# A change to a kernel

A Trainium2 kernel in raw Bass. Each change is traced through the code before it is run; then its result is given, and at the end why.

## The inputs

From the reference program:

~~~python
kernel_name = 'mk_vit_tower_d2_tok_img1024_r4_3e6fa6'
~~~

The reference program's inputs, by name, type and shape:

~~~text
x: float32 [16, 3, 112, 112]
L0_tok_W: float32 [256, 768]
L0_attn_Wq: float32 [256, 256]
L0_attn_Wk: float32 [256, 256]
L0_attn_Wv: float32 [256, 256]
L0_attn_Wb: float32 [256, 4]
L0_attn_conv_q: float32 [4, 256]
L0_attn_conv_k: float32 [4, 256]
L0_attn_conv_v: float32 [4, 256]
L0_attn_g_rms: float32 [64]
L0_attn_Wo: float32 [256, 256]
L0_attn_ln_g: float32 [256]
L0_attn_ln_b: float32 [256]
L0_ffn_wr: float32 [256, 8]
L0_ffn_br: float32 [8]
L0_ffn_w1: float32 [8, 256, 1024]
L0_ffn_b1: float32 [8, 1024]
L0_ffn_w2: float32 [8, 1024, 256]
L0_ffn_b2: float32 [8, 256]
L1_attn_norm_in_w: float32 [256]
L1_attn_conv_w: float32 [256, 1, 4]
L1_attn_conv_b: float32 [256]
L1_attn_q_w: float32 [256, 1024]
L1_attn_k_w: float32 [256, 1024]
L1_attn_v_w: float32 [256, 1024]
L1_attn_out_w: float32 [1024, 256]
L1_attn_alpha_w: float32 [256, 1024]
L1_attn_alpha_b: float32 [1024]
L1_attn_beta_w: float32 [256, 16]
L1_attn_beta_b: float32 [16]
L1_attn_head_norm_w: float32 [16, 64]
L1_attn_u1_w: float32 [256, 64]
L1_attn_u1_b: float32 [64]
L1_attn_u2_w: float32 [64, 256]
L1_attn_u2_b: float32 [256]
L1_attn_ff_norm_w: float32 [256]
L1_attn_ff_w1: float32 [256, 1024]
L1_attn_ff_w3: float32 [256, 1024]
L1_attn_ff_w2: float32 [1024, 256]
L1_ffn_w1: float32 [1024, 256]
L1_ffn_b1: float32 [1024]
L1_ffn_w2: float32 [256, 1024]
L1_ffn_b2: float32 [256]
~~~

## The kernel

This version passes the check below. Parts that the changes do not touch are left out, as marked.

~~~python
import concourse.bass as bass
from concourse import mybir
from contextlib import ExitStack
F32 = mybir.dt.float32
BF16 = mybir.dt.bfloat16
I32 = mybir.dt.int32
ALU = mybir.AluOpType
ACT = mybir.ActivationFunctionType
AX = mybir.AxisListType
P = 128
B, T, TP = 16, 49, 64
D, KT = 256, 2
BP, HB = B // 2, B // 2
# ... lines 14 to 16 left out
H0, H1, DH = 4, 16, 64
# ... lines 18 to 23 left out
for _name, _n in (("convq", 8), ("convk", 8), ("convv", 8), ("g_rms", 1), ("ln_g", 2), ("ln_b", 2),
# ... lines 25 to 40 left out
def tower(nc, patches, tok_w, qkv0_w, wo0, small_w, moe_w1, moe_w2, moe_b1, moe_b2, rows, params, consts, masks,
          qka_w, v_w, out_w, u2_w, ff_w13, ff_w2, ffn_w1, ffn_w2, out):
    ctx = ExitStack()
    with ctx:
        def sb(name, cols, dt=F32):
            return ctx.enter_context(nc.sbuf_tensor(name, [P, cols], dt))
        def sem(name):
            return ctx.enter_context(nc.semaphore(name))
        par = sb("par", NPAR)
        con = sb("con", NCON)
        msk = sb("msk", NMASK, I32)
        small = sb("small", 2 * (4 + 8 + 16 + 64))
        u2 = sb("u2", D)
        row = sb("row", 8 + 16)
        H = sb("H", KT * B * TP)[:, :].rearrange("p (k b t) -> p k b t", k=KT, b=B)
        X = sb("X", KT * B * TP)[:, :].rearrange("p (k b t) -> p k b t", k=KT, b=B)
        Y = sb("Y", KT * B * TP)[:, :].rearrange("p (k b t) -> p k b t", k=KT, b=B)
        work = sb("work", 4 * B * TP)
        WK = work[:, :].rearrange("p (s b t) -> p s b t", s=4, b=B)
        XC, SQ = WK[:, 0:2], WK[:, 2:4]
        sd = sb("sd", 2 * HN)[:, :].rearrange("p (n b t) -> p n b t", n=2, b=HB)
        ss = sb("ss", B * TP)[:, :].rearrange("p (b t) -> p b t", b=B)
        sys_cols = sb("sys_cols", 2 * 2 * 2 * BL)[:, :].rearrange("p (k c t) -> p k c t", k=2, c=2)
        root = sb("root", 2 * P)
        inv_k, beta_k, beta_2, q_eps, y_var = [sb(x, P) for x in ("inv_k", "beta_k", "beta_2", "q_eps", "y_var")]
        beta_tok = sb("beta_tok", P)
        sc = sb("sc", 7 * BP * E)[:, :].rearrange("p (s b e) -> p s b e", s=7, b=BP)
        scm = sb("scm", 6 * BP)[:, :].rearrange("p (s b) -> p s b", s=6)
        cmp = sb("cmp", NT * E)
        place = sb("place", 2 * BP + NT, I32)
# ... lines 71 to 74 left out
        arena = sb("arena", AR)
# ... lines 76 to 78 left out
        PS = ctx.enter_context(nc.psum_tensor("PS", [P, 8, 512], F32))
        def bank(i, p=slice(0, P)):
# ... lines 81 to 104 left out
        D0 = at(8288, H0 * BP * DH).rearrange("p (h b v) -> p h b v", h=H0, b=BP)
# ... lines 106 to 118 left out
        YG = at(8288, BP * D).rearrange("p (b n) -> p b n", b=BP)
        NW = 4
        MW = [at(o, 4096) for o in (24608, 28704, 10400, 14496)]
        MW1 = [w[:, 0:2048].rearrange("p (k n) -> p k n", k=KT) for w in MW]
        MW2 = [w[:, 2048:4096].rearrange("p (f n) -> p f n", f=FT) for w in MW]
        MB1 = [at(18592 + 8 * i, 8) for i in range(NW)]
        MB2 = [at(18592 + 8 * NW + D * i, D) for i in range(NW)]
        ZR = at(24608, NT * D)
        A1 = at(0, H1 * BP * T).rearrange("p (h b t) -> p h b t", h=H1, b=BP)
        PT1 = at(6272, H1 * BP * T).rearrange("p (h b t) -> p h b t", h=H1, b=BP)
        W1 = at(12544, BP * H1 * DH).rearrange("p (b n) -> p b n", b=BP)
        OT1 = at(0, FT * B * T).rearrange("p (k b t) -> p k b t", k=FT, b=B)
        S0 = 12544 + 8192
        NS1, TS1, TX1 = at(S0, BL * 4 * BL), at(S0 + 2500, BL * 4 * BL), at(S0 + 5000, BL * P)
        U1 = at(S0 + 8200, H1 * BP * T).rearrange("p (h b t) -> p h b t", h=H1, b=BP)
        D1 = at(S0, H1 * BP * DH).rearrange("p (h b v) -> p h b v", h=H1, b=BP)
        XP1 = at(S0, KT * B * 52).rearrange("p (k b t) -> p k b t", k=KT, b=B)
        big = B * TP
        QB = [at(S0 + i * big, big).rearrange("p (b t) -> p b t", b=B) for i in range(2)]
        KB = [at(S0 + (2 + i) * big, big).rearrange("p (b t) -> p b t", b=B) for i in range(2)]
        PB = [at(S0 + (4 + i) * big, big).rearrange("p (b t) -> p b t", b=B) for i in range(2)]
        SB = at(S0 + 6 * big, big).rearrange("p (b t) -> p b t", b=B)
        KI = [at(S0 + (7 + i) * big, big).rearrange("p (b t) -> p b t", b=B) for i in range(2)]
        MV = [at(S0 + 9 * big + i * 768, 768).rearrange("p (b c s) -> p b c s", b=B, c=2) for i in range(2)]
        VW = at(S0 + 10752, KT * 1024).rearrange("p (k n) -> p k n", k=KT)
        OW = at(S0 + 8200 + 6272, FT * D).rearrange("p (f n) -> p f n", f=FT)
        GW = [at(S0 + 12800 + i * KT * 3 * P, KT * 3 * P).rearrange("p (k c n) -> p k c n", k=KT, c=3) for i in range(2)]
        FW13 = at(S0, KT * 2 * 1024).rearrange("p (k c n) -> p k c n", k=KT, c=2)
        FW2 = at(S0 + 4096, FT * D).rearrange("p (f n) -> p f n", f=FT)
        LW1 = at(6272, KT * 1024).rearrange("p (k n) -> p k n", k=KT)
        LW2 = at(6272 + 2048, FT * D)
        LQ = at(6272 + 4096, FT * D // 2).bitcast(BF16).rearrange("p (f n) -> p f n", f=FT)
# ... lines 151 to 162 stand in the diff
            count, centres = 0, 0
            def __init__(self, src, dst, eps, center=True):
                self.src, self.dst, self.eps, self.center = src, dst, eps, center
# ... lines 166 to 172 stand in the diff
                        for k in range(KT):
# ... lines 174 to 179 stand in the diff
                        m = nc.tensor.matmul(bank(2 + n), c("mean"), half(SQ[:, k], n),
                                             start=(k == 0), stop=(k == KT - 1))
                    m.then_inc(self.s["var_summed"], 1)
            def act(self, act, wait=None):
                if wait is not None:
                    wait(act)
                for n in range(2):
                    if self.center:
                        act.wait_ge(self.s["centred"], self.vc + n + 1)
                    nc.scalar.activation(half(SQ, n), half(XC if self.center else self.src, n),
                                         ACT.Square).then_inc(self.s["squared"], 1)
                for n in range(2):
                    act.wait_ge(self.s["var_summed"], self.v + n + 1)
                    nc.scalar.activation(sd[:, n], bank(2 + n), ACT.Sqrt,
                                         bias=c(self.eps)).then_inc(self.s["rooted"], 1)
            def dve_center(self, dve):
                if self.center:
                    for n in range(2):
                        dve.wait_ge(self.s["mean_summed"], self.vc + n + 1)
                        nc.vector.tensor_tensor(half(XC, n), half(self.src, n), over(bank(n), KT),
                                                ALU.subtract).then_inc(self.s["centred"], 1)
            def dve_invert(self, dve, n):
                dve.wait_ge(self.s["rooted"], self.v + n + 1)
                nc.vector.reciprocal(sd[:, n], sd[:, n]).then_inc(self.s["inverted"], 1)
                dve.wait_ge(self.s["inverted"], self.v + n + 1)
            def dve(self, dve):
                self.dve_center(dve)
                for n in range(2):
                    self.dve_invert(dve, n)
                    nc.vector.tensor_tensor(half(self.dst, n), half(XC, n), over(sd[:, n], KT),
                                            ALU.mult).then_inc(self.s["done"], 1)
# ... lines 211 to 239 left out
        class Delta:
            s = {n: sem("delta_" + n) for n in (
# ... lines 242 to 264 left out
            def wait(self, eng, name, value):
                eng.wait_ge(self.s[name], self.before.get(name, 0) + value)
# ... lines 267 to 269 left out
            def pool(self, pool):
# ... lines 271 to 286 left out
                for h in range(self.nh):
                    self.wait(pool, "z_kept", 2 * (h + 1))
                    w = self.W[:, :, h * DH:(h + 1) * DH]
# ... lines 290 to 371 left out
                            PS[:, g % 4, r * S:(r + 1) * S],
                            self.TXf[:, (4 * g + r) * P:(4 * g + r + 1) * P], c("ident")[0:S, 0:S])
                    m.then_inc(self.s["turned_out"], 1)
            def act_roots(self, act):
                S = self.S
                self.wait(act, "sums_turned", 1)
                for i in range(2):
                    nc.scalar.activation(
                        root[:, i * S:(i + 1) * S].rearrange("p (h b) -> p b h", h=self.nh),
                        PS[:, 4, 0:BP * 32].rearrange("p (b k h) -> p b k h", b=BP, k=2)[:, :, i, 0:self.nh],
                        ACT.Sqrt, bias=self.root_bias).then_inc(self.s["rooted"], 1)
            def act_out(self, act):
                S = self.S
                for g in range(self.NGO):
                    self.wait(act, "turned_out", g + 1)
                    for k, name in enumerate(("first", "second")):
                        n = min(4, (BL, T - BL)[k] - 4 * g)
                        if n > 0:
                            m = nc.scalar.activation(
                                self.Um[:, :, k * BL + 4 * g:k * BL + 4 * g + n],
                                PS[:, g % 4, 0:n * S].rearrange("p (r s) -> p s r", r=n),
                                ACT.Copy, scale=c(name))
                            m.then_inc(self.s["u_kept"], 1)
            NU = 2 * NGO - 1
            def part(self, cc, n=T):
                return slice(TP * cc, TP * cc + n)
            def pe_apply(self, pe):
                self.wait(pe, "u_kept", self.NU)
                for i in range(self.nh + 3):
                    h = i
                    if h < self.nh:
                        for cc in range(2):
# ... lines 404 to 409 stand in the diff
                            m.then_inc(self.s["d1_mm"], 1)
                    h = i - 1
                    if 0 <= h < self.nh:
                        for cc in range(2):
# ... lines 414 to 419 stand in the diff
                                                     self.D[self.part(cc, BL), h, b, :], start=True, stop=True)
                            m.then_inc(self.s["z_mm"], 1)
                    h = i - 3
# ... lines 423 to 433 stand in the diff
                def outputs(h):
                    for cc in range(2):
                        self.wait(pe, f"delta{cc}", h + 1)
                        if h:
                            self.wait(pe, f"out{cc}", h)
                        r = self.part(cc)
                        for b in range(BP):
                            m = nc.tensor.matmul(PS[r, cc, b * DH:(b + 1) * DH],
                                                 self.PT[r, h, b, :], self.D[r, h, b, :], start=True, stop=True)
                        m.then_inc(self.s["out_mm"], 1)
                def turn(j):
                    self.wait(pe, "y_done", j + 1)
                    for q_ in range(2):
                        if j:
                            self.wait(pe, "y_kept", 2 * (j - 1) + q_ + 1)
                        for b in range(4):
                            m = nc.tensor.transpose(PS[:, 2 + q_, b * P:(b + 1) * P],
                                                    self.W[:, 4 * q_ + b, j * P:(j + 1) * P], c("ident"))
                        m.then_inc(self.s["y_turned"], 1)
                def project(f):
                    self.wait(pe, "y_kept", 2 * (f + 1))
                    for u in range(4):
                        m = nc.tensor.matmul(bank(4 + u), self.OW[:, f, (u // 2) * P:(u // 2 + 1) * P],
                                             half(self.OT[:, f], u % 2), start=(f == 0), stop=(f == n - 1))
                    m.then_inc(self.s["proj_mm"], 1)
                n = self.nh // 2
                self.wait(pe, "delta0", self.nh)
                self.wait(pe, "delta1", self.nh)
                for g in range(n + 3):
                    if g < n:
                        outputs(2 * g)
                    if 0 <= g - 2 < n:
                        turn(g - 2)
                    if g < n:
                        outputs(2 * g + 1)
                    if g >= 3:
                        project(g - 3)
            def y(self, g):
                return self.W[:, :, g * P:(g + 1) * P].rearrange("p b (h v) -> p b h v", h=2)
            def squares(self, g):
                return work[:, (g % 4) * big:(g % 4 + 1) * big]
            def sums(self, x, g):
                return x[:, g * 2 * BP:(g + 1) * 2 * BP].rearrange("p (h b) -> p b h", h=2)
            def keep_out(self, eng, op, cc, g):
                for h in (2 * g, 2 * g + 1):
                    self.wait(eng, "out_mm", 2 * h + cc + 1)
                    op(self.W[self.part(cc), :, h * DH:(h + 1) * DH],
                       PS[self.part(cc), cc, :].rearrange("p (b v) -> p b v", b=BP)).then_inc(self.s[f"out{cc}"], 1)
# ... lines 482 to 488 stand in the diff
                    if i < self.nh:
                        for cc in range(2):
                            self.wait(act, "d1_mm", 2 * i + cc + 1)
                            nc.scalar.activation(
                                self.D[self.part(cc, BL), i],
                                PS[self.part(cc, BL), cc, :].rearrange("p (b v) -> p b v", b=BP),
                                ACT.Copy).then_inc(self.s["d1_kept"], 1)
                    if i >= 3:
                        self.keep_delta(act, lambda o, i: nc.scalar.activation(o, i, ACT.Copy), 0, i - 3)
                n = self.nh // 2
                for g in range(n + 2):
                    if g < n:
                        self.keep_out(act, lambda o, i: nc.scalar.activation(o, i, ACT.Copy), 0, g)
                        self.wait(act, "out0", 2 * g + 2)
                        self.wait(act, "out1", 2 * g + 2)
                        if g >= 4:
                            self.wait(act, "y_step", 2 * (g - 4) + 1)
                        nc.scalar.activation(self.squares(g).rearrange("p (b n) -> p b n", b=BP),
                                             self.W[:, :, g * P:(g + 1) * P], ACT.Square) \
                            .then_inc(self.s["squared"], 1)
                    if 1 <= g <= n:
                        self.wait(act, "y_step", 2 * (g - 1) + 2)
                        v = y_var[:, (g - 1) * 2 * BP:g * 2 * BP]
                        nc.scalar.activation(v, v, ACT.Sqrt).then_inc(self.s["y_rooted"], 1)
                    if g >= 2:
                        for q_ in range(2):
                            self.wait(act, "y_turned", 2 * (g - 2) + q_ + 1)
                            nc.scalar.activation(
                                self.OT[:, g - 2, 8 * q_:8 * q_ + 8, :],
                                PS[:, 2 + q_, :].rearrange("p (b t) -> p b t", t=TP)[:, :, 0:T],
                                ACT.Copy, scale=self.gain(g - 2)).then_inc(self.s["y_kept"], 1)
            def dve_apply(self, dve):
                for i in range(1, self.nh + 3):
                    h = i - 1
                    if h < self.nh:
                        for cc in range(2):
# ... lines 525 to 527 left out
                            r = self.part(cc)
                            nc.vector.tensor_tensor(
                                self.ZT[h % 2][r], PS[r, 2 + cc, :].rearrange("p (b v) -> p b v", b=BP),
                                beta_2[r, h * BP:(h + 1) * BP].unsqueeze(2).broadcast_to([T, BP, DH]),
# ... lines 532 to 535 left out
                for g in range(n + 1):
                    if g < n:
# ... lines 538 to 543 left out
                        nc.vector.scalar_tensor_tensor(v, v, 1.0 / DH, self.sums(q_eps, g), ALU.mult, ALU.add) \
                            .then_inc(self.s["y_step"], 1)
                    if g:
# ... lines 547 to 552 left out
                        nc.vector.tensor_tensor(y, y, self.sums(y_var, j).unsqueeze(3).broadcast_to([P, BP, 2, DH]),
                                                ALU.mult).then_inc(self.s["y_done"], 1)
        tok_mm, tok_kept = sem("tok_mm"), sem("tok_kept")
        ln_a = Norm(H, X, "eps5")
        proj0, proj0_kept = sem("proj0"), sem("proj0_kept")
        beta0_mm, beta0_kept = sem("beta0_mm"), sem("beta0_kept")
        conv0, silu0 = sem("conv0"), sem("silu0")
        qk_sq, qk_sum, qk_done = [sem("qk0_" + x) for x in ("squared", "summed", "kept")]
        v0_turned, v0_kept = sem("v0_turned"), sem("v0_kept")
        pairs0_mm, pairs0_kept = sem("pairs0_mm"), sem("pairs0_kept")
        delta0 = Delta(None, H0, A0, PT0, W0, U0, D0, OT0, NS0, TS0, TX0, c("eps6"), None, 1e-5,
                       lambda j: pcol("g_rms"), WO0)
        wo_kept = sem("wo_kept")
        ln_b = Norm(Y, Y, "eps5")
        aff, res0 = sem("ln_affine"), sem("residual0")
        ln_c = Norm(H, X, "eps5")
        sc_mm, sc_step, ranks_mm, x_turned, x_kept, cleared, scattered = [sem("route_" + x) for x in (
            "scores", "step", "ranks", "turned", "x_kept", "cleared", "scattered")]
        stored = [sem(f"answers_stored{i}") for i in range(2)]
        xs_loaded = [sem(f"rows_loaded{i}") for i in range(3)]
        xt_mm, xt_kept, up_mm, gelu, down_mm, y_kept, gathered, y_turned, moe_res = [
            sem("moe_" + x) for x in ("rows_turned", "rows_kept", "up", "gelu", "down", "kept",
                                      "gathered", "turned", "res")]
        ln_d = Norm(H, X, "eps5")
        rms_in = Norm(X, None, "eps6", center=False)
        cvw, conv1, silu1 = sem("conv1_in"), sem("conv1"), sem("silu1")
        b1_mm, b1_kept, v1_mm, v1_kept = sem("beta1_mm"), sem("beta1_kept"), sem("v1_mm"), sem("v1_kept")
        g_mm, g_kept, g_sq, g_sum, g_norm = [sem("g_" + x) for x in ("mm", "kept", "squared", "summed", "added")]
        lv_mm, lv_kept, lv_dec, lv_kd, lv_qd = [sem("level_" + x) for x in ("mm", "kept", "decays", "k", "q")]
        dg_mm = sem("diagonal_mm")
        delta1 = Delta(delta0, H1, A1, PT1, W1, U1, D1, OT1, NS1, TS1, TX1, 0.0, 1e-6, 1e-6,
                       lambda j: pcol("head_norm", j), OW)
        gate_mm, gate_act = sem("gate_mm"), sem("gate_act")
        ow_kept = sem("ow_kept")
        rms_ff = Norm(X, None, "eps6", center=False)
        rff = sem("rms_ff_out")
        ff_mm, ff_silu, ff_g, ff_down, ff_res = [sem("ff_" + x) for x in ("mm", "silu", "gated", "down", "res")]
        ln_e = Norm(H, X, "eps5")
        wq_step, l_mm, l_relu, l_q, l_quant, l_down, fin = [
            sem("ffn_" + x) for x in ("wq", "mm", "relu", "step", "quantized", "down", "fin")]
        def wait_on(s, v):
            return lambda eng: eng.wait_ge(s, v)
# ... lines 595 to 665 left out
        def _(sp):
# ... lines 667 to 717 left out
        def _(pool):
# ... lines 719 to 738 left out
            pool.wait_ge(moe_res, BP)
# ... lines 740 to 787 left out
        def _(act):
            act.wait_ge(loads["consts"], 96)
            for u in range(4):
                act.wait_ge(tok_mm, u + 1)
                nc.scalar.activation(half(H[:, u // 2], u % 2), bank(u), ACT.Copy).then_inc(tok_kept, 1)
            ln_a.act(act)
# ... lines 794 to 813 left out
            ln_b.act(act)
            ln_c.act(act)
# ... lines 816 to 827 left out
            ln_d.act(act)
            rms_in.act(act, wait_on(Norm.s["done"], ln_d.vc + 2))
# ... lines 830 to 849 left out
                        if g:
                            act.wait_ge(g_sum, 2 * g)
                        nc.scalar.activation(half(WK[:, cc], n), half(dst, n), ACT.Square).then_inc(g_sq, 1)
                    else:
                        nc.scalar.activation(half(dst, n), bank(u % 4), ACT.Sigmoid,
                                             bias=pcol("alpha_b", g)).then_inc(g_kept, 1)
            delta1.act_roots(act)
            for n in range(2):
                act.wait_ge(gate_mm, n + 1)
                nc.scalar.activation(sd[0:DH, n], bank(5 + n, slice(0, DH)), ACT.Silu,
                                     bias=pcol("u1_b", 0, slice(0, DH))).then_inc(gate_act, 1)
            for u in range(4):
                act.wait_ge(gate_mm, 3 + u)
                nc.scalar.activation(half(Y[:, u // 2], u % 2), bank(7), ACT.Sigmoid,
                                     bias=pcol("u2_b", u // 2)).then_inc(gate_act, 1)
            delta1.act_out(act)
            delta1.act_apply(act)
            rms_ff.act(act, wait_on(ow_kept, 8))
            for f in range(FT):
                for n in range(2):
                    act.wait_ge(ff_mm, 2 * f + n + 1)
                    if f >= 3:
                        act.wait_ge(ff_down, f - 2)
                    nc.scalar.activation(G1[:, f % 3, n * HN:(n + 1) * HN], PS[:, 4 + 2 * n, 0:HN], ACT.Silu) \
                        .then_inc(ff_silu, 1)
            ln_e.act(act)
            for f in range(FT):
                act.wait_ge(l_mm, f + 1)
                if f >= 2:
                    act.wait_ge(l_quant, f - 1)
                nc.scalar.activation(QT[:, f % 2].rearrange("p (n x) -> p n x", n=2),
                                     PS[:, 4 + 2 * (f % 2):6 + 2 * (f % 2), 0:HN], ACT.Relu,
# ... lines 882 to 887 stand in the diff
                m_, n = u // 2, u % 2
                for k in range(PK):
                    m = nc.tensor.matmul(PS[:, u, 0:HN], TW[:, k, m_ * P:(m_ + 1) * P], XP[:, k, n * HN:(n + 1) * HN],
# ... lines 891 to 897 stand in the diff
                pe.wait_ge(Norm.s["done"], ln_a.vc + n + 1)
                if u >= 4:
                    pe.wait_ge(proj0_kept, u - 3)
                for k in range(KT):
                    m = nc.tensor.matmul(bank(4 + u % 4), QW[:, k, j * P:(j + 1) * P], half(X[:, k], n),
                                         start=(k == 0), stop=(k == KT - 1))
                m.then_inc(proj0, 1)
            pe.wait_ge(zeroed, 9)
            for b in range(BP):
                for k in range(KT):
                    m = nc.tensor.matmul(PS[:, 0, b * H0:(b + 1) * H0],
                                         X[:, k, 2 * b:2 * b + 2].rearrange("p b t -> p (b t)"), wb0[:, k],
                                         start=(k == 0), stop=(k == KT - 1))
            m.then_inc(beta0_mm, 1)
            pe.wait_ge(proj0_kept, 12)
            for n in range(2):
                for j in range(4):
                    pe.wait_ge(qk_sq, j + 1)
                    m = nc.tensor.matmul(bank(4 + n, slice(0, 32)), pick(j // 2, j % 2), half(WK[:, j], n),
                                         start=(j == 0), stop=(j == 3))
                m.then_inc(qk_sum, 1)
            pe.wait_ge(silu0, 6)
            pe.wait_ge(beta0_kept, 1)
            for b in range(BP):
                if b >= 4:
                    pe.wait_ge(v0_kept, b - 3)
                for k in range(KT):
                    m = nc.tensor.transpose(PS[:, b % 4, k * P:(k + 1) * P],
                                            VF[:, k, 2 * b:2 * b + 2].rearrange("p b t -> p (b t)"), c("ident"))
                m.then_inc(v0_turned, 1)
            pe.wait_ge(qk_done, 2)
            pe.wait_ge(v0_kept, 8)
            for u in range(4):
                g, q_ = u // 2, u % 2
                if u >= 2:
                    pe.wait_ge(pairs0_kept, 2 * (u - 1))
                for hd in range(2):
                    r = slice(DH * hd, DH * hd + DH)
                    for b in range(8):
                        bb = 8 * q_ + b
                        m = nc.tensor.matmul(
                            PS[TP * (b % 2):TP * (b % 2) + TP, 2 * (u % 2) + hd,
                               (b // 2) * 2 * T:(b // 2 + 1) * 2 * T],
                            KQ[r, g, 0, bb, :], KQ[r, g, :, bb, 0:T], start=True, stop=True)
                m.then_inc(pairs0_mm, 1)
            pe.wait_ge(pairs0_kept, 8)
            delta0.pe_in(pe)
            delta0.wait(pe, "rows_in", delta0.NGI)
# ... lines 946 to 953 stand in the diff
                    nc.tensor.matmul(PS[:, 4, b * E:(b + 1) * E],
                                     X[:, k, 2 * b:2 * b + 2].rearrange("p b t -> p (b t)"), wr[:, k],
                                     start=(k == 0), stop=False)
                m = nc.tensor.matmul(PS[:, 4, b * E:(b + 1) * E], c("ones")[0:1], br_row, start=False, stop=True)
            m.then_inc(sc_mm, 1)
            for b in range(BP):
                if b >= 4:
                    pe.wait_ge(x_kept, b - 3)
                for k in range(KT):
                    m = nc.tensor.transpose(PS[:, b % 4, k * P:(k + 1) * P],
                                            X[:, k, 2 * b:2 * b + 2].rearrange("p b t -> p (b t)"), c("ident"))
                m.then_inc(x_turned, 1)
            pe.wait_ge(sc_step, 7)
            for i, name in enumerate(("upto_rows", "ones")):
                m = nc.tensor.matmul(PS[:, 5, i * BP * E:(i + 1) * BP * E], c(name),
                                     sc[:, 3].rearrange("p b e -> p (b e)"), start=True, stop=True)
            m.then_inc(ranks_mm, 1)
            pe.wait_ge(x_kept, BP)
            def turn(j):
                pe.wait_ge(xs_loaded[j % 3], 16 * (j // 3 + 1))
                if j >= 2:
                    pe.wait_ge(xt_kept, j - 1)
                for k in range(KT):
                    m = nc.tensor.transpose(PS[:, j % 2, k * P:(k + 1) * P], XS[:, j % 3, k * P:(k + 1) * P], c("ident"))
                m.then_inc(xt_mm, 1)
            def up(j):
                pe.wait_ge(w_loaded[j % NW], 64 * (j // NW + 1))
                pe.wait_ge(xt_kept, j + 1)
                if j >= 2:
                    pe.wait_ge(gelu, FT * (j - 1))
                for f in range(FT):
                    for k in range(KT):
                        m = nc.tensor.matmul(PS[:, 4 + 2 * (j % 2) + f // 4, (f % 4) * P:(f % 4 + 1) * P],
                                             MW1[j % NW][:, k, f * P:(f + 1) * P], XT[:, j % 2, k],
                                             start=(k == 0), stop=(k == KT - 1))
                    if f % 4 == 3:
                        m.then_inc(up_mm, 1)
            def down(j):
                if j >= 2:
                    pe.wait_ge(y_kept, j - 1)
                nc.tensor.matmul(PS[:, 2 + j % 2, 0:D], c("ones")[0:1], MB2[j % NW][0:1], start=True, stop=False)
                for f in range(FT):
                    pe.wait_ge(gelu, FT * j + f + 1)
                    m = nc.tensor.matmul(PS[:, 2 + j % 2, 0:D], G[:, j % 2, f], MW2[j % NW][:, f],
                                         start=False, stop=(f == FT - 1))
                m.then_inc(down_mm, 1)
            pe.wait_ge(sc_step, N_ROUTE)
            turn(0)
            for j in range(NT):
                up(j)
                if j + 1 < NT:
                    turn(j + 1)
                if j:
                    down(j - 1)
            down(NT - 1)
            pe.wait_ge(gathered, 16 * BP)
            for b in range(BP):
                if b >= 4:
                    pe.wait_ge(moe_res, b - 3)
# ... lines 1013 to 1020 stand in the diff
                    nc.tensor.matmul(PS[:, 0, b * H1:(b + 1) * H1],
                                     Y[:, k, 2 * b:2 * b + 2].rearrange("p b t -> p (b t)"), wb1[:, k],
                                     start=(k == 0), stop=False)
                m = nc.tensor.matmul(PS[:, 0, b * H1:(b + 1) * H1], c("ones")[0:1], bb_row, start=False, stop=True)
            m.then_inc(b1_mm, 1)
            pe.wait_ge(loads["v1"], 16)
            for u in range(2 * BP):
                b, n = u // 2, u % 2
                if u >= 4:
                    pe.wait_ge(v1_kept, u - 3)
                for k in range(KT):
                    m = nc.tensor.matmul(PS[:, 4 + u % 4, :], Y[:, k, 2 * b:2 * b + 2].rearrange("p b t -> p (b t)"),
                                         VW[:, k, n * 512:(n + 1) * 512], start=(k == 0), stop=(k == KT - 1))
                m.then_inc(v1_mm, 1)
            pe.wait_ge(b1_kept, 1)
            pe.wait_ge(v1_kept, 2 * BP)
            def project(g, us=range(6)):
                pe.wait_ge(g_loaded[g % 2], 16 * (g // 2 + 1))
                for u in us:
                    if g and u < 4:
                        pe.wait_ge(g_norm, 2 * g)
                    if u >= 4:
                        pe.wait_ge(g_kept, 6 * g + u - 3)
                    for k in range(KT):
                        m = nc.tensor.matmul(bank(u % 4), GW[g % 2][:, k, u // 2], half(Y[:, k], u % 2),
                                             start=(k == 0), stop=(k == KT - 1))
                    m.then_inc(g_mm, 1)
            def lengths(g, ns=range(2)):
                pe.wait_ge(g_kept, 6 * (g + 1))
                for n in ns:
                    for cc in range(2):
                        pe.wait_ge(g_sq, 4 * g + 2 * cc + n + 1)
# ... lines 1053 to 1055 left out
            def level(g, l, between):
# ... lines 1057 to 1063 left out
                for hd in range(2):
                    r = slice(DH * hd, DH * hd + DH)
# ... lines 1066 to 1073 left out
            def diagonal(g):
# ... lines 1075 to 1078 left out
                for hd in range(2):
                    r = slice(DH * hd, DH * hd + DH)
                    for b in range(B):
                        m = nc.tensor.matmul(
                            PS[TP * (b % 2):TP * (b % 2) + T, pb + hd, (b // 2) * T:(b // 2 + 1) * T],
                            KB[g % 2][r, b, 0:T], QB[g % 2][r, b, 0:T], start=True, stop=True)
                m.then_inc(dg_mm, 1)
            project(0)
            lengths(0)
            between = ((lambda g: project(g, (0,)), lambda g: project(g, (1,))),
                       (lambda g: project(g, (2,)), None),
                       (lambda g: project(g, (3,)), lambda g: project(g, (4,))),
                       (lambda g: project(g, (5,)), None),
                       (None, lambda g: lengths(g, (0,))),
                       (None, lambda g: lengths(g, (1,))))
            for g in range(FT):
                for l in range(len(LEVELS)):
                    level(g, l, between[l])
                diagonal(g)
            pe.wait_ge(lv_kept, 7 * FT)
            delta1.pe_in(pe)
            delta1.wait(pe, "lengths", delta1.n_lengths + 1)
            for n in range(2):
                for k in range(KT):
                    m = nc.tensor.matmul(bank(5 + n, slice(0, DH)), u1[:, k], half(X[:, k], n),
                                         start=(k == 0), stop=(k == KT - 1))
                m.then_inc(gate_mm, 1)
            for u in range(4):
                pe.wait_ge(gate_act, 2 + u)
                nc.tensor.matmul(bank(7), u2[0:DH, (u // 2) * P:(u // 2 + 1) * P], sd[0:DH, u % 2],
                                 start=True, stop=True).then_inc(gate_mm, 1)
            delta1.wait(pe, "rows_in", delta1.NGI)
            pe.wait_ge(gate_act, 6)
# ... lines 1112 to 1118 stand in the diff
                for n in range(2):
                    if f:
                        pe.wait_ge(ff_g, 2 * (f - 1) + n + 1)
                    for cc in range(2):
                        for k in range(KT):
                            m = nc.tensor.matmul(bank(4 + 2 * n + cc), FW13[:, k, cc, f * P:(f + 1) * P],
                                                 half(SQ[:, k], n), start=(k == 0), stop=(k == KT - 1))
                    m.then_inc(ff_mm, 1)
            def ff_dn(f):
                pe.wait_ge(ff_g, 2 * f + 2)
                for v in range(4):
                    m = nc.tensor.matmul(PS[:, v, 0:HN], FW2[:, f, (v // 2) * P:(v // 2 + 1) * P],
                                         G1[:, f % 3, (v % 2) * HN:(v % 2) * HN + HN],
                                         start=(f == 0), stop=(f == FT - 1))
                m.then_inc(ff_down, 1)
            pe.wait_ge(loads["ff2"], 16)
            for f in range(FT):
                ff_up(f)
# ... lines 1137 to 1143 stand in the diff
                if f >= 2:
                    pe.wait_ge(l_relu, f - 1)
                for n in range(2):
                    for k in range(KT):
                        m = nc.tensor.matmul(bank(4 + 2 * (f % 2) + n), LW1[:, k, f * P:(f + 1) * P],
                                             half(X[:, k], n), start=(k == 0), stop=(k == KT - 1))
                m.then_inc(l_mm, 1)
            def l_dn(f):
                pe.wait_ge(l_quant, f + 1)
                for v in range(4):
                    m = nc.tensor.matmul(PS[:, v, 0:HN], LQ[:, f, (v // 2) * P:(v // 2 + 1) * P],
                                         HQ[:, f % 2, (v % 2) * HN:(v % 2) * HN + HN],
                                         start=(f == 0), stop=(f == FT - 1))
                m.then_inc(l_down, 1)
            for f in range(FT):
                l_up(f)
                if f:
                    l_dn(f - 1)
# ... lines 1162 to 1167 stand in the diff
            taps = ("convq", "convk", "convv")
            dst0 = [KQ[:, 0, 1], KQ[:, 1, 1], KQ[:, 0, 0], KQ[:, 1, 0], VF[:, 0], VF[:, 1]]
            for j in range(6):
                dve.wait_ge(proj0_kept, 2 * (j + 1))
                conv(dve, dst0[j][:, :, 0:T], CV[:, j], taps[j // 2], TAPS * (j % 2), None, conv0, 4 * j)
            for n in range(2):
                dve.wait_ge(qk_sum, n + 1)
                nc.vector.tensor_copy(half(ss[0:32], n), bank(4 + n, slice(0, 32))).then_inc(qk_done, 1)
            for b in range(BP):
                dve.wait_ge(v0_turned, b + 1)
                bt = beta_tok[:, 0:H0 * BP].rearrange("p (h b) -> p h b", h=H0)[:, :, b:b + 1]
                nc.vector.tensor_tensor(W0[:, b].rearrange("p (h v) -> p h v", h=H0),
                                        PS[:, b % 4, 0:D].rearrange("p (h v) -> p h v", h=H0),
                                        bt.broadcast_to([P, H0, DH]), ALU.mult).then_inc(v0_kept, 1)
            for u in range(4):
                g, q_ = u // 2, u % 2
                dve.wait_ge(pairs0_mm, u + 1)
                src = PS[:, 2 * (u % 2):2 * (u % 2) + 2, 0:8 * T].rearrange("p h (b c t) -> p h b c t", b=4, c=2)
                for cc, (dst, name) in enumerate(((A0, "strict"), (PT0, "upto"))):
                    m = mask(name).unsqueeze(1).unsqueeze(1).broadcast_to([P, 2, 4, T])
                    nc.vector.copy_predicated(dst[:, 2 * g:2 * g + 2, 4 * q_:4 * q_ + 4, :], m, src[:, :, :, cc]) \
                        .then_inc(pairs0_kept, 1)
            delta0.dve_solve(dve)
            delta0.dve_apply(dve)
            for u in range(4):
                delta0.wait(dve, "proj_mm", H0 // 2)
                nc.vector.tensor_tensor(half(Y[:, u // 2], u % 2), bank(4 + u), half(X[:, u // 2], u % 2), ALU.add) \
                    .then_inc(wo_kept, 1)
            ln_b.dve(dve)
            for n in range(2):
                for k in range(KT):
                    y = half(Y[:, k], n)
                    dve.wait_ge(Norm.s["done"], ln_b.vc + n + 1)
                    nc.vector.tensor_scalar(y, y, pcol("ln_g", k), pcol("ln_b", k), ALU.mult, ALU.add).then_inc(aff, 1)
                dve.wait_ge(aff, 2 * (n + 1))
                nc.vector.tensor_tensor(half(H, n), half(H, n), half(Y, n), ALU.add).then_inc(res0, 1)
            ln_c.dve(dve)
# ... lines 1205 to 1219 left out
            for b in range(BP):
                dve.wait_ge(y_turned, b + 1)
                h = H[:, :, 2 * b:2 * b + 2, 0:T]
                nc.vector.tensor_tensor(
                    h, h, PS[:, 4 + b % 4, 0:D].rearrange("p (k c t) -> p k c t", k=KT, c=2)[:, :, :, 0:T],
                    ALU.add).then_inc(moe_res, 1)
            ln_d.dve(dve)
            nc.vector.memset(XP1[:, :, :, 0:3], 0.0).then_inc(cvw, 1)
            for n in range(2):
                rms_in.dve_invert(dve, n)
# ... lines 1230 to 1237 left out
            for u in range(2 * BP):
# ... lines 1239 to 1241 left out
                nc.vector.tensor_tensor(W1[:, b, n * 512:(n + 1) * 512].rearrange("p (h v) -> p h v", h=8),
                                        PS[:, 4 + u % 4, :].rearrange("p (h v) -> p h v", h=8),
                                        bt.broadcast_to([P, 8, DH]), ALU.mult).then_inc(v1_kept, 1)
# ... lines 1245 to 1267 left out
            def keep_level(g, l):
# ... lines 1269 to 1274 left out
                for cc, dst in enumerate((A1, PT1)):
                    for hd in range(2):
# ... lines 1277 to 1279 left out
                        for (o, s_), (mo, _) in zip(second_halves(h, src, (d,)), second_halves(h, mk, (d,))):
# ... lines 1281 to 1305 left out
            for u in range(4):
                k, n = u // 2, u % 2
                nc.vector.tensor_tensor(half(Y[:, k], n), half(Y[:, k], n), bank(4 + u), ALU.mult).then_inc(ow_kept, 1)
                dve.wait_ge(ow_kept, 2 * u + 1)
                nc.vector.tensor_tensor(half(X[:, k], n), half(X[:, k], n), half(Y[:, k], n), ALU.add) \
                    .then_inc(ow_kept, 1)
            for n in range(2):
                rms_ff.dve_invert(dve, n)
# ... lines 1314 to 1321 left out
            for n in range(2):
                dve.wait_ge(ff_down, FT)
                nc.vector.tensor_tensor(half(X, n), half(X, n),
                                        PS[:, n:n + 3:2, 0:HN].rearrange("p k (b t) -> p k b t", b=HB), ALU.add) \
                    .then_inc(ff_res, 1)
                dve.wait_ge(ff_res, 2 * n + 1)
                nc.vector.tensor_tensor(half(H, n), half(H, n), half(X, n), ALU.add).then_inc(ff_res, 1)
            ln_e.dve(dve)
# ... lines 1330 to 1358 left out
def _constants(np):
# ... lines 1360 to 1364 left out
    put("pick", np.arange(62)[None] == 30 + r[:, None] // DH)
# ... lines 1366 to 1438 left out
~~~

## The check

Each version is built for the chip and then run in the instruction-level simulator with its race detector on. The run must end, and the outputs must be finite and agree with the reference within bounds. A version can fail by a data race, a semaphore race, a deadlock, NaN or inf, wrong values, a read of memory that it has not written, or a refusal by the build. The simulator fills memory that was never written with NaN and refuses most reads of bytes that still belong to an earlier tile.

## Change 1, to the kernel above

~~~diff
--- before.py
+++ after.py
@@ -151,12 +151,17 @@
         G1 = at(12544, 3 * B * T).rearrange("p (s n) -> p s n", s=3)
         QT = at(15544, 8 * B * T).rearrange("p (s n) -> p s n", s=8)
         HQ = at(15544 + 8 * B * T, 2 * B * T // 2).bitcast(BF16).rearrange("p (s n) -> p s n", s=2)
+        fill = sb("fill", P)[:, :].bitcast(BF16)
         loads = {n: sem("loaded_" + n) for n in (
             "patches", "tok_w", "consts", "qkv0", "wo0", "v1", "out_w", "ff13", "ff2", "ffn1", "ffn2")}
         w_loaded = [sem(f"expert_loaded{i}") for i in range(NW)]
         g_loaded = [sem(f"heads_loaded{i}") for i in range(2)]
         out_stored = sem("out_stored")
         zeroed = sem("zeroed")
+        fill_ready = sem("fill_ready")
+        def spin(n, i):
+            for _ in range(n):
+                nc.tensor.matmul(PS[:, i, 0:2 * P], fill[:, 0:P], fill, start=True, stop=True)
         class Norm:
             s = {n: sem("norm_" + n) for n in
                  ("mean_summed", "centred", "squared", "var_summed", "rooted", "inverted", "done")}
@@ -166,7 +171,8 @@
                 self.v, self.vc = Norm.count, Norm.centres
                 Norm.count += 2
                 Norm.centres += 2 * center
-            def pe(self, pe, wait):
+            def pe(self, pe, wait, spare, n_spin=16):
+                spin(n_spin, spare)
                 wait(pe)
                 if self.center:
                     for n in range(2):
@@ -174,6 +180,7 @@
                             m = nc.tensor.matmul(bank(n), c("mean"), half(self.src[:, k], n),
                                                  start=(k == 0), stop=(k == KT - 1))
                         m.then_inc(self.s["mean_summed"], 1)
+                spin(10, 7)
                 for n in range(2):
                     pe.wait_ge(self.s["squared"], self.v + n + 1)
                     for k in range(KT):
@@ -404,6 +411,7 @@
                             if h:
                                 self.wait(pe, "d1_kept", 2 * (h - 1) + cc + 1)
                             r, n = self.part(cc, BL), DH
+                            spin(1, 7)
                             for b in range(BP):
                                 m = nc.tensor.matmul(PS[r, cc, b * n:(b + 1) * n], self.U[r, h, b, 0:BL],
                                                      self.W[r, b, h * n:(h + 1) * n], start=True, stop=True)
@@ -414,6 +422,7 @@
                             self.wait(pe, "d1_kept", 2 * h + cc + 1)
                             if h:
                                 self.wait(pe, "z_kept", 2 * (h - 1) + cc + 1)
+                            spin(1, 7)
                             for b in range(BP):
                                 m = nc.tensor.matmul(PS[self.part(cc), 2 + cc, b * DH:(b + 1) * DH],
                                                      self.A[self.part(cc, BL), h, b, :],
@@ -423,11 +432,12 @@
                     if 0 <= h:
                         self.wait(pe, "w_kept", h + 1)
                         for cc in range(2):
-                            if h >= 2:
-                                self.wait(pe, f"delta{cc}", h - 1)
+                            if h:
+                                self.wait(pe, f"delta{cc}", h)
                             r = self.part(cc)
+                            spin(1, 7)
                             for b in range(BP):
-                                m = nc.tensor.matmul(PS[r, 4 + cc + 2 * (h % 2), b * DH:(b + 1) * DH],
+                                m = nc.tensor.matmul(PS[r, 4 + cc, b * DH:(b + 1) * DH],
                                                      self.U[r, h, b, :], self.W[r, b, h * DH:(h + 1) * DH],
                                                      start=True, stop=True)
                             m.then_inc(self.s["delta_mm"], 1)
@@ -482,7 +492,7 @@
             def keep_delta(self, eng, op, cc, h):
                 self.wait(eng, "delta_mm", 2 * h + cc + 1)
                 op(self.D[self.part(cc), h],
-                   PS[self.part(cc), 4 + cc + 2 * (h % 2), :].rearrange("p (b v) -> p b v", b=BP)) \
+                   PS[self.part(cc), 4 + cc, :].rearrange("p (b v) -> p b v", b=BP)) \
                     .then_inc(self.s[f"delta{cc}"], 1)
             def act_apply(self, act):
                 for i in range(self.nh + 3):
@@ -882,6 +892,8 @@
                                      bias=pcol("ffn_b1", f)).then_inc(l_relu, 1)
         @block.tensor
         def _(pe):
+            pe.wait_ge(fill_ready, 1)
+            spin(60, 7)
             pe.wait_ge(loads["tok_w"], 16)
             pe.wait_ge(loads["patches"], 16)
             for u in range(4):
@@ -891,7 +903,7 @@
                                          start=(k == 0), stop=(k == PK - 1))
                 m.then_inc(tok_mm, 1)
             pe.wait_ge(loads["consts"], 96)
-            ln_a.pe(pe, wait_on(tok_kept, 4))
+            ln_a.pe(pe, wait_on(tok_kept, 4), 7, 0)
             pe.wait_ge(loads["qkv0"], 16)
             for u in range(12):
                 j, n = u // 2, u % 2
@@ -946,8 +958,8 @@
             delta0.pe_out(pe)
             pe.wait_ge(loads["wo0"], 16)
             delta0.pe_apply(pe)
-            ln_b.pe(pe, wait_on(wo_kept, 4))
-            ln_c.pe(pe, wait_on(res0, 2))
+            ln_b.pe(pe, wait_on(wo_kept, 4), 0)
+            ln_c.pe(pe, wait_on(res0, 2), 7, 50)
             pe.wait_ge(Norm.s["done"], ln_c.vc + 2)
             for b in range(BP):
                 for k in range(KT):
@@ -1013,8 +1025,8 @@
                 for k in range(KT):
                     m = nc.tensor.transpose(PS[:, 4 + b % 4, k * P:(k + 1) * P], YG[:, b, k * P:(k + 1) * P], c("ident"))
                 m.then_inc(y_turned, 1)
-            ln_d.pe(pe, wait_on(moe_res, BP))
-            rms_in.pe(pe, wait_on(Norm.s["done"], ln_d.vc + 2))
+            ln_d.pe(pe, wait_on(moe_res, BP), 0, 10)
+            rms_in.pe(pe, wait_on(Norm.s["done"], ln_d.vc + 2), 7, 50)
             pe.wait_ge(silu1, 2)
             for b in range(BP):
                 for k in range(KT):
@@ -1112,7 +1124,7 @@
             delta1.pe_out(pe)
             pe.wait_ge(loads["out_w"], 16)
             delta1.pe_apply(pe)
-            rms_ff.pe(pe, wait_on(ow_kept, 8))
+            rms_ff.pe(pe, wait_on(ow_kept, 8), 0, 30)
             pe.wait_ge(loads["ff13"], 16)
             pe.wait_ge(rff, 4)
             def ff_up(f):
@@ -1137,7 +1149,7 @@
                 if f:
                     ff_dn(f - 1)
             ff_dn(FT - 1)
-            ln_e.pe(pe, wait_on(ff_res, 4))
+            ln_e.pe(pe, wait_on(ff_res, 4), 7, 20)
             pe.wait_ge(loads["ffn1"], 16)
             pe.wait_ge(Norm.s["done"], ln_e.vc + 2)
             def l_up(f):
@@ -1162,6 +1174,7 @@
             l_dn(FT - 1)
         @block.vector
         def _(dve):
+            nc.vector.memset(fill, 0.0).then_inc(fill_ready, 1)
             dve.wait_ge(loads["consts"], 96)
             dve.wait_ge(zeroed, 9)
             ln_a.dve(dve)
~~~

### Trace

1. The diff, hunk by hunk.
 - Setup: new SBUF `fill` (P fp32 columns viewed as 256 bf16), semaphore `fill_ready`, and helper `spin(n, i)`, which writes `PS[:, i, 0:256]` from `fill`.
 - `Norm.pe`: new arguments `spare, n_spin`; `spin(n_spin, spare)` before `wait(pe)`; `spin(10, 7)` before the variance sums.
 - `pe_apply`: `spin(1, 7)` before the d1, z and delta groups. Delta output moves from banks 4..7 to 4 and 5. The wait changes from `delta{cc}` h-1 (h>=2) to h (h>=1).
 - `keep_delta`: reads bank `4 + cc`.
 - PE start: waits `fill_ready` 1, then `spin(60, 7)`.
 - Norm calls (spare, n_spin): ln_a 7/0, ln_b 0/16, ln_c 7/50, ln_d 0/10, rms_in 7/50, rms_ff 0/30, ln_e 7/20.
 - Vector start: memset of `fill`, incrementing `fill_ready`.

2. Operands of `spin`. `fill` is 128 x 256 bf16. `fill[:, 0:P]` is a 128x128 stationary operand, and the moving operand has 256 columns. The output is 256 fp32 = 1024 bytes, half of one 2 KiB bank. Both inputs are in SBUF and the output is in PSUM, which is legal for TensorE. `.bitcast(BF16)` on a view is also how `LQ` and `HQ` are made. `spin` is a name in `tower`, so methods of `Norm` and `Delta` reach it by closure. Space grows by 512 bytes per partition; `AR`, `NPAR`, `NCON` and other sizes are left out, so no total can be formed.

3. Who writes `fill` before the first read? `nc.vector.memset(fill, 0.0).then_inc(fill_ready, 1)` is the first Vector instruction and waits for nothing. PE begins with `pe.wait_ge(fill_ready, 1)`. The value goes 0 to 1 once and has one incrementer, so neither NaN nor a semaphore race comes from it. No printed line writes `fill` again.

4. Does `start=True` in `spin` clear an open group's bits? The Trainium skill's PSUM page says such a matmul clears the written bits over the whole bank in the quadrants it touches. Groups left open across other instructions are `project` (banks 4..7, f = 0..n-1), `ff_dn` and `l_dn` (0..3), and the variance sums (2, 3). The `pe_apply` spins all lie in the first loop, before `project(0)`. `spin(10, 7)` lies between the mean groups, already closed with `stop`, and the first variance matmul. No spin stands inside an open group.

5. Start and ln_a. `spin(60, 7)` runs while nothing else has used PSUM in the printed lines; the token projection uses banks 0..3. ln_a spins 0 before its wait, then 10 on bank 7. The later `bank(4 + u % 4)` at u=3 is a write by the same engine. No reader of bank 7 exists yet.

6. Delta single-buffering, with nh = 4 (delta0).
 - i=3, h=0: PE waits `w_kept` 1 and writes banks 4 and 5. `act` at i=3 calls `keep_delta(..., 0, 0)`, raising `delta0` to 1.
 - i=4, h=1: PE waits `delta0` 1 and `delta1` 1. Both banks have been read, so overwriting is ordered.
 - i=6, h=3, the last: it waits 3 and 3. Afterwards PE waits `delta0` and `delta1` at nh, so `project` can reuse banks 4 and 5.
 The counts match: keeping h-1 brings the counter to h.

7. Could that tighter wait close a cycle? Take nh = 16, middle i=9. PE issues d1(9), z(8), then delta(6), waiting `delta0` 6. Scalar provides that at its i=8, after d1(8), and needs `delta_mm` 2*5+1, which PE gave at i=8. PE's own d1(9) waits `d1_kept` 2*8+cc+1, which Scalar gives at the start of its i=8. The arguments run strictly backwards, so the Scalar half cannot cycle. At i=18, h=15, the last needed keep is h=14, from i=17. The Vector half keeps cc=1 in left-out lines 532 to 535; its loop bound `range(1, self.nh + 3)` agrees with h=i-3, but the call itself is unseen.

8. Bank 7 in `pe_apply`: who could be reading it? For delta1, the gate writes bank 7 and Scalar reads it; `pe.wait_ge(gate_act, 6)` precedes `pe_out`. For delta0, projection readers were waited for by `proj0_kept` 12, pairs use banks 0..3, `act_roots` reads bank 4, and `pe_out` uses `g % 4`. The banks of `pe_in` are partly left out; PE does wait `rows_in` at NGI and `u_kept` at NU before the first spin. Inside the loop d1 uses banks 0 and 1, z uses 2 and 3, delta uses 4 and 5. Banks 6 and 7 no longer have a reader there.

9. ln_b and rms_ff spin on bank 0 before waiting. Bank 0's last reader is `keep_out` with cc=0. Scalar waits `out0` 2g+2 before squaring, and `y_rooted` for the last pair follows that on the same queue. Vector's normalization needs that root and increments `y_done`; its waits are in left-out lines. PE's last `turn` waits `y_done` n. The reads are therefore behind PE through that chain. Then `spin(10, 7)` comes after `wait(pe)`: `wo_kept` 4 or `ow_kept` 8 covers the Vector reads of bank 7 (u=3).

10. ln_c spins 50 on bank 7 before waiting. The last bank 7 reader was the wo residual, waited for in ln_b's `wait_on(wo_kept, 4)`. Vector's `dve_center` may still be reading banks 0 and 1, which the spin avoids.

11. ln_d spins 10 on bank 0 while Vector may read banks 4..7 for `moe_res`. Bank 0 last held row turns (`j % 2`); `up(NT-1)` waited `xt_kept` NT, so every turn has been copied out. After `wait_on(moe_res, BP)` bank 7 is free for `spin(10, 7)`. rms_in then spins 50 on bank 7, with no reader since.

12. ln_e spins 20 on bank 7 before `ff_res`. Bank 7 held the cc=1, n=1 feed-forward half. `ff_dn(FT-1)` waits `ff_g` 2*FT, and the gate product consumes that half; its reading lines are left out, but `ff_up` already reuses the bank on the same `ff_g` count. Banks 0..3, which Vector reads for `ff_res`, are untouched by this spin. `l_up` later writes bank 7 itself.

13. Do different row tiles meet in one bank? The spins use all 128 rows on bank 7 or 0. In `pe_apply` the half-row matmuls write other banks. The gate's 64-row matmul on bank 7 ended with a Scalar read that PE waited for, and the last half-row writes to bank 0 were copied out before its spin. No overlap remains.

14. Weighing. No spin result is read, no group loses its bits, and the narrower delta buffering has a matching wait. The riskiest new access is ln_b's and rms_ff's bank 0 spin ahead of its wait, closed by `self.wait(pe, "y_done", j + 1)` behind Scalar's `out0` wait. Residual doubt lies in left-out lines and total space. The version is forecast to pass.

Verdict before the run: it passes the check (chance of passing: 89 in 100).

### Result

The version passed the check.

## Why change 1 passed

A near version failed with a data race:

~~~text
PsumBankConflict: PSUM bank conflict (core 0): DVE READ(PS) and the earlier PE WRITE(PS) both use PSUM bank 0, partitions 0-31, and nothing orders them: the earlier instruction is PE instruction #647 and engine DVE is only synchronized with PE instructions through #635.
Prior Instruction I-2757 :  PE Matmult out=[dt.float32@PS_set:[[4096, 128], [1, 256]]] in=[dt.bfloat16@fill_set:[[256, 128], [1, 256]], dt.bfloat16@fill_set:[[256, 128], [1, 128]]] start_tensor_calc=True stop_tensor_calc=True tile_size=(128, 128) tile_position=(0, 0) 
[cut]
~~~

From that version to this one:

~~~diff
--- before.py
+++ after.py
@@ -181,5 +181,5 @@
                                                  start=(k == 0), stop=(k == KT - 1))
                         m.then_inc(self.s["mean_summed"], 1)
-                spin(10, spare)
+                spin(10, 7)
                 for n in range(2):
                     pe.wait_ge(self.s["squared"], self.v + n + 1)
~~~

The change could most easily have broken in `Norm.pe`, at the spin between the mean and variance sums. By then PE has issued both mean groups, and Vector may still be reading `over(bank(n), KT)`, banks 0 and 1, in `dve_center`. PE reaches the spin without waiting for `centred`; only the later `squared` wait lies behind those reads. `spin(10, 7)` keeps the writes in bank 7.

The near version had `spin(10, spare)`, and `ln_b` and `ln_d` pass 0, so zeros went into the bank holding the mean. The message fits: the write's inputs are `fill`, and Vector reads bank 0 synchronized through PE #635. Two more mean matmuls and ten spins reach #647. The site is likely `ln_b`, the first centred norm with spare 0; the call is not named.

Bank 7 is free there: `wo_kept` 4 and `moe_res` 8 lie behind its Vector readers. The spin before `wait(pe)` may use bank 0, because its earlier readers have finished.

The deciding rule is in the message, and the Trainium skill's PSUM page agrees: two engines may not touch one bank and quadrant unordered. That page says colliding reads mostly return wrong data on the chip; that was not run.

The trace in hindsight. The forecast was right, but the riskiest place was missed. Step 9 decided bank 7 for `spin(10, 7)` with `wo_kept` 4; Step 4 looked at that spin only for cleared bits, and no step set it against the mean reads. Step 10 is false: "Vector's `dve_center` may still be reading banks 0 and 1". By `ln_c`'s first spin, PE had waited `squared` for both halves of `ln_b`, each behind `centred`, and `ln_c`'s own centring waits for later matmuls. Step 4 also wrongly lists the variance sums among the groups left open across other instructions: each half's KT matmuls are issued one after the other, with no other PE matmul between them. Step 9 leaned on left-out Vector waits, though printed lines close it: `project` waits `y_kept`, which Scalar issues after its `out0` wait. Steps 2, 7, 8 and 12 also rested on left-out lines; the pass settles those doubts for the simulator.

To carry over. When filler matmuls are added between a producer group and a later wait, check each filler's bank against readers that the just-issued group has released, as well as against readers from before the preceding wait.
